# Gated scan, ternary feed-forward and chunked linear attention layers on two sequences

A Trainium2 kernel in Tile, and a series of changes to it. Each change is traced through the code, then its result is given.

The kernel keeps the residual `x_sb` in SBUF and runs a gated scan with a ternary-weight feed-forward in `front`, then a chunked linear attention, then the feed-forward again. Attention walks 32 steps, two batches by sixteen chunks of 128 rows; each step builds `uT` and `oT` in PSUM from running sums (`inter`) and in-chunk products (`intra`), with `Seven` and `ffn_in` using seven-product matrix multiplication. PE, DVE, Activation and Pool run in the order of the code under `tc.manual_schedule`, and semaphores derived from tile accesses order the engines among each other. The feed-forward weights are parked in DRAM by `ffn_weights_away` and reloaded into the slots of `wk`, `wk_t`, `wv` and `wv_t` near the end of attention, where `Last` starts the final feed-forward.

## The inputs

The reference program's inputs, by name, type and shape:

~~~text
L0_attn_a_x: float32 [2, 2048, 256]
L0_attn_a_gamma: float32 [256]
L0_attn_a_w_qkva: float32 [768, 256]
L0_attn_b_W_q: float32 [256, 1024]
L0_attn_b_W_k: float32 [256, 1024]
L0_attn_b_W_v: float32 [256, 1024]
L0_attn_b_W_o: float32 [1024, 256]
L0_ffn_W1: float32 [1024, 256]
L0_ffn_b1: float32 [1024]
L0_ffn_W2: float32 [256, 1024]
L0_ffn_b2: float32 [256]
~~~

## The kernel

This version passes the check below. Parts that the changes do not touch are left out, as marked.

~~~python
from contextlib import ExitStack
import concourse.bass as bass
import concourse.tile as tile
from concourse import mybir
from concourse.masks import make_identity, make_upper_triangular
from concourse._compat import with_exitstack
FP = mybir.dt.float32
AF = mybir.ActivationFunctionType
ALU = mybir.AluOpType
AX = mybir.AxisListType
P = 128
B, T, D = 2, 2048, 256
ND = D // P
FF = 4 * D
NF = FF // P
H, DK = 16, 64
NPR = H * DK // P
NCH = B * T // P
CPB = T // P
BC = 4
BT = BC * P
NBLK = T // BT
CH = 64
SQ = 32
NQ = P // SQ
HF, HB, HD, HK = NF // 2, BT // 2, D // 2, H * DK // 2
LN_EPS = 1e-5
RMS_EPS = 1e-12
# ... lines 29 to 44 left out
):
# ... lines 46 to 48 left out
    const = ctx.enter_context(tc.tile_pool(name="const", bufs=1))
    psum_pool = ctx.enter_context(tc.tile_pool(name="psum", bufs=1, space=bass.MemoryType.PSUM))
    rings = {"ps": list(range(8))}
    def bank(shape, name, tag="ps"):
        ring = rings[tag]
        ring.append(ring.pop(0))
        return psum_pool.tile(shape, FP, tag=f"bank{ring[-1]}", bufs=1, name=name)
    def three_rings():
        order = rings["ps"]
        rings.update(ps=order[:4], uT=order[4:6], oT=order[6:])
    x_sb = const.tile([P, NCH, D], FP, name="x_sb")
    b1_sb = const.tile([P, NF], FP, name="b1_sb")
    b2_sb = const.tile([P, D], FP, name="b2_sb")
    wq = const.tile([P, ND, H * DK], FP, tag="wq", name="wq")
    wk = const.tile([P, ND, H * DK], FP, tag="wk", name="wk")
    wv = const.tile([P, ND, H * DK], FP, tag="wv", name="wv")
    wo = const.tile([P, NPR, D], FP, name="wo")
    ident = const.tile([P, P], FP, name="ident")
    mask2 = const.tile([P, CH], FP, name="mask2")
    mhalf = const.tile([P, BC], FP, name="mhalf")
    wq_t = const.tile([P, 3, HK], FP, tag="wq_t", name="wq_t")
    wk_t = const.tile([P, 3, HK], FP, tag="wk_t", name="wk_t")
    wv_t = const.tile([P, 3, HK], FP, tag="wv_t", name="wv_t")
    norm_pool = ctx.enter_context(tc.tile_pool(name="norm", bufs=2))
    front_ctx = ctx.enter_context(ExitStack())
    early = front_ctx.enter_context(tc.tile_pool(name="early", bufs=1))
    wqkva = early.tile([P, ND, 3 * D], FP, name="wqkva")
    gam = early.tile([P, ND], FP, name="gam")
    w1 = early.tile([P, ND, FF], FP, name="w1")
    w2 = early.tile([P, NF, D], FP, name="w2")
    w1_s = early.tile([P, 3, HF * P], FP, name="w1_s")
    w2_t3 = early.tile([P, 3, HF, HD], FP, name="w2_t3")
    dram = ctx.enter_context(tc.tile_pool(name="dram", bufs=1, space=bass.MemoryType.DRAM))
    blocks = [b * CPB + k * BC for k in range(NBLK) for b in range(B)]
    def rows(ap, g0, n):
        return ap[g0 * P : (g0 + n) * P, :].rearrange("(c p) d -> p c d", p=P)
    for c in range(BC):
# ... lines 86 to 101 left out
    mask = early.tile([P, P], FP, name="mask")
# ... lines 103 to 110 left out
    ones = early.tile([P, P], FP, name="ones")
# ... lines 112 to 115 left out
    def chunks(g0, n=BC):
        return list(range(g0, g0 + n))
    def norm_stats(pool, cs, rms=False, bias=False, between=None):
        n, g0 = len(cs), cs[0]
        st = pool.tile([P, BC, 6], FP, tag="st", name=f"st{g0}")
        mv = pool.tile([P, BC, 2], FP, tag="mv", name=f"mv{g0}")
        rs = pool.tile([P, BC], FP, tag="rs", name=f"rs{g0}")
# ... lines 123 to 136 left out
        if bias:
            nb = pool.tile([P, BC], FP, tag="nb", name=f"nb{g0}")
# ... lines 139 to 141 left out
    def norm_rows(pool, cs, stats, xn=None, **kw):
        mv, rs, nb = stats
        if xn is None:
            xn = pool.tile([P, len(cs), D], FP, tag="xn", name=f"xn{cs[0]}", **kw)
        for c, g in enumerate(cs):
            if nb is None:
                nc.vector.tensor_scalar(
                    xn[:, c, :], x_sb[:, g, :], mv[:, c, 0:1], rs[:, c : c + 1],
                    ALU.subtract, ALU.mult,
                )
            else:
                nc.scalar.activation(
                    xn[:, c, :], x_sb[:, g, :], AF.Identity,
                    bias=nb[:, c : c + 1], scale=rs[:, c : c + 1],
                )
        return xn
    def norm_turned(pool, cs, xn, rms=False, xnT=None, **kw):
        n, g0 = len(cs), cs[0]
        if xnT is None:
            xnT = pool.tile([P, ND, n * P], FP, tag="xnT", name=f"xnT{g0}", **kw)
        if not rms and ND * n * P <= 512:
            pt = bank([P, ND, n * P], f"pt{g0}")
            for d in range(ND):
                for c in range(n):
                    nc.tensor.transpose(
                        pt[:, d, c * P : (c + 1) * P], xn[:, c, d * P : (d + 1) * P], ident
                    )
            nc.scalar.copy(xnT, pt)
            return xnT
        xn = xn if isinstance(xn, list) else [xn]
        m = n // len(xn)
        for d in range(ND):
            pt = bank([P, n * P], f"pt{g0}_{d}")
            for c in range(n):
                nc.tensor.transpose(
                    pt[:, c * P : (c + 1) * P], xn[c // m][:, c % m, d * P : (d + 1) * P], ident
                )
            if rms:
                nc.scalar.activation(xnT[:, d, :], pt, AF.Copy, scale=gam[:, d : d + 1])
            else:
                nc.scalar.copy(xnT[:, d, :], pt)
        return xnT
    def ternary_sum(pool, w, name, on_vector):
        wf = w.rearrange("p c e -> p (c e)")
        n = wf.shape[1] // D
        part = pool.tile([P, n], FP, tag="part", name=f"part_{name}")
# ... lines 188 to 192 left out
        for k in range(n):
            size = pool.tile([P, D], FP, tag="abs", name=f"abs_{name}{k}")
            nc.scalar.activation(size, wf[:, k * D : (k + 1) * D], AF.Abs, accum_out=part[:, k : k + 1])
        return part
    def ternary_total(pool, part, name):
        tot = pool.tile([P, 1], FP, tag="tot", name=f"tot_{name}")
        nc.vector.tensor_reduce(tot, part, AX.X, ALU.add)
        return tot
    def ternary_scale(pool, w, tot, name):
        n = w.shape[1] * w.shape[2]
        pm = bank([P, 1], f"pm_{name}")
        nc.tensor.matmul(pm, lhsT=ones, rhs=tot, start=True, stop=True)
        hs = pool.tile([P, 1], FP, tag="hs", name=f"hs_{name}")
        nc.vector.tensor_scalar(hs, pm, 1.0 / (P * n), 1e-8, ALU.mult, ALU.max)
        nc.vector.tensor_scalar_mul(hs, hs, 0.5)
        nhs = pool.tile([P, 1], FP, tag="nhs", name=f"nhs_{name}")
        nc.vector.tensor_scalar_mul(nhs, hs, -1.0)
        return hs, nhs
    def ternary_part(pool, w, scale, part, name):
        hs, nhs = scale
        n = w.shape[1] * w.shape[2] // 4
        wf = w.rearrange("p c e -> p (c e)")[:, part * n : (part + 1) * n]
        t = pool.tile([P, n], FP, tag="t", name=f"t_{name}{part}")
        nc.vector.scalar_tensor_tensor(t, wf, hs, wf, ALU.is_gt, ALU.subtract)
        nc.vector.scalar_tensor_tensor(t, wf, nhs, t, ALU.is_lt, ALU.subtract)
        nc.gpsimd.tensor_tensor(wf, wf, t, ALU.subtract)
    def scan_part(pool, g0, n, xnT, e, last, between=None):
        nt = n * P
        ps = []
        for part in (2, 1, 0):
            pq = bank([P, BT], f"pq{g0}_{e}_{part}")
            col = part * D + e * P
            for d in range(ND):
                nc.tensor.matmul(
# ... lines 227 to 229 left out
            ps.append(pq[:, :nt])
            if part == 2 and between:
                between()
        pa, pkv, pq = ps
        a = pool.tile([P, BT], FP, tag="a", name=f"a{g0}_{e}")
        nc.scalar.activation(a[:, :nt], pa, AF.Sigmoid)
        sc = pool.tile([P, BT], FP, tag="sc", name=f"sc{g0}_{e}")
        nc.vector.tensor_tensor_scan(sc[:, :nt], a[:, :nt], pkv, last.get(e, 0.0), ALU.mult, ALU.add)
        end = pool.tile([P, 1], FP, tag="end", bufs=6, name=f"end{g0}_{e}")
        nc.gpsimd.tensor_copy(end, sc[:, nt - 1 : nt])
        last[e] = end
        y = pool.tile([P, BT], FP, tag="y", name=f"y{g0}_{e}")
        nc.vector.tensor_tensor(y[:, :nt], sc[:, :nt], pq, ALU.mult)
        return y
    def scan_add(g0, n, ys):
        for e, y in enumerate(ys):
            py = bank([P, BC, P], f"py{g0}_{e}")
            for c in range(n):
                nc.tensor.transpose(py[:, c, :], y[:, c * P : (c + 1) * P], ident)
            xs = x_sb[:, g0 : g0 + n, e * P : (e + 1) * P]
            nc.vector.tensor_tensor(xs, xs, py[:, :n, :], ALU.add)
    def ffn_weights_in():
        lo, hi = slice(0, HF * P), slice(HF * P, FF)
        A11, A12, A21, A22 = w1[:, 0, lo], w1[:, 1, lo], w1[:, 0, hi], w1[:, 1, hi]
        S1, S2, S3, S4 = w1_s[:, 0, :], w1_s[:, 1, :], A21, w1_s[:, 2, :]
        nc.gpsimd.tensor_tensor(S1, A21, A22, ALU.add)
        nc.gpsimd.tensor_tensor(S2, S1, A11, ALU.subtract)
        nc.gpsimd.tensor_tensor(S3, A11, A21, ALU.subtract)
        nc.gpsimd.tensor_tensor(S4, A12, S2, ALU.subtract)
    def ffn_weights_out(first):
        lo, hi = slice(0, HF), slice(HF, NF)
        l, r = slice(0, HD), slice(HD, D)
        B11, B12, B21, B22 = w2[:, lo, l], w2[:, lo, r], w2[:, hi, l], w2[:, hi, r]
        T1, T2, T3, T4 = w2_t3[:, 0], w2_t3[:, 1], B12, w2_t3[:, 2]
        if first:
            nc.gpsimd.tensor_tensor(T1, B12, B11, ALU.subtract)
        else:
            nc.gpsimd.tensor_tensor(T2, B22, T1, ALU.subtract)
            nc.gpsimd.tensor_tensor(T3, B22, B12, ALU.subtract)
            nc.gpsimd.tensor_tensor(T4, B21, T2, ALU.subtract)
    kept = {}
    def ffn_weights_away():
        for nm, w in (("w1", w1), ("w1_s", w1_s), ("w2", w2), ("w2_t3", w2_t3)):
            kept[nm] = dram.tile(w.shape, FP, tag=f"d{nm}", name=f"d{nm}")
            nc.sync.dma_start(out=kept[nm], in_=w)
    def ffn_weights_back(nm, tag):
        w = const.tile(kept[nm].shape, FP, tag=tag, name=f"{nm}_back")
        nc.scalar.dma_start(out=w, in_=kept[nm])
        return w
    def weights_kv(w, t):
        l, r = slice(0, HK), slice(HK, H * DK)
        B11, B12, B21, B22 = w[:, 0, l], w[:, 0, r], w[:, 1, l], w[:, 1, r]
        T1, T2, T3, T4 = t[:, 0, :], t[:, 1, :], B12, t[:, 2, :]
        nc.gpsimd.tensor_tensor(T1, B12, B11, ALU.subtract)
        nc.gpsimd.tensor_tensor(T2, B22, T1, ALU.subtract)
        nc.gpsimd.tensor_tensor(T3, B22, B12, ALU.subtract)
        nc.gpsimd.tensor_tensor(T4, B21, T2, ALU.subtract)
    def ffn_rows(pool, g0, xnT, ts=None):
        if ts is None:
            t = pool.tile([P, 4, HB], FP, tag="xT", bufs=1, name=f"xT{g0}")
            ts = [t[:, i, :] for i in range(4)]
        l, r = slice(0, HB), slice(HB, BT)
        B11, B12, B21, B22 = xnT[:, 0, l], xnT[:, 0, r], xnT[:, 1, l], xnT[:, 1, r]
        T1, T2, T3, T4 = ts
        nc.gpsimd.tensor_tensor(T1, B12, B11, ALU.subtract)
        nc.gpsimd.tensor_tensor(T2, B22, T1, ALU.subtract)
        nc.gpsimd.tensor_tensor(T3, B22, B12, ALU.subtract)
        nc.gpsimd.tensor_tensor(T4, B21, T2, ALU.subtract)
        return xnT, ts
    def ffn_in(g0, rhs, hT, tags=("ps", "ps", "ps"), apart=False):
        xnT, (T1, T2, T3, T4) = rhs
        l, r = slice(0, HB), slice(HB, BT)
        lo, hi = slice(0, HF * P), slice(HF * P, FF)
        A11, A12, S3, A22 = w1[:, 0, lo], w1[:, 1, lo], w1[:, 0, hi], w1[:, 1, hi]
        S1, S2, S4 = w1_s[:, 0, :], w1_s[:, 1, :], w1_s[:, 2, :]
        B11, B21, B22 = xnT[:, 0, l], xnT[:, 1, l], xnT[:, 1, r]
        X, Y, Z = {}, {}, {}
        def product(at, a, name, tag, A, Bm):
            new = a not in at
            if new:
                at[a] = bank([P, 2, HB], f"h{name}{g0}_{a}", tag)
            for j in range(2):
                f = 2 * a + j
                nc.tensor.matmul(
                    at[a][:, j, :], lhsT=A[:, f * P : (f + 1) * P], rhs=Bm,
                    start=(new and j == 0), stop=True, skip_group_check=True,
                )
        def C(i, k, a):
            return hT[a + (2 if i == 2 else 0)][:, :, l if k == 1 else r]
        def gelu(i, k, a, src=None):
            for j in range(2):
                f = 2 * a + j + (HF if i == 2 else 0)
                out = C(i, k, a)[:, j, :]
                nc.scalar.activation(
                    out, out if src is None else src[:, j, :], AF.Gelu, bias=b1_sb[:, f : f + 1]
                )
        def p1(a):
            product(X, a, "x", tags[0], A11, B11)
            nc.scalar.copy(C(1, 1, a), X[a])
            if apart:
                nc.vector.tensor_tensor(C(1, 1, a), C(1, 1, a), Y[a], ALU.add)
        def p2(a):
            product(Y, a, "y", tags[1], A12, B21)
            if apart:
                return
            nc.vector.tensor_tensor(C(1, 1, a), C(1, 1, a), Y[a], ALU.add)
            if a == 1:
                gelu(1, 1, 0)
        def p6(a):
            product(X, a, "x", tags[0], S2, T2)
            nc.scalar.copy(C(1, 2, a), X[a])
            if apart:
                gelu(1, 1, a)
            elif a == 0:
                gelu(1, 1, 1)
        def p5(a):
            product(Z, a, "z", tags[2], S1, T1)
            nc.vector.tensor_copy(C(2, 2, a), Z[a])
        def p7(a):
            product(X, a, "x", tags[0], S3, T3)
            nc.vector.tensor_tensor(C(2, 2, a), C(2, 2, a), X[a], ALU.add)
            gelu(2, 2, a)
        def p3(a):
            product(Z, a, "z", tags[2], S4, B22)
            nc.vector.tensor_tensor(C(1, 2, a), C(1, 2, a), Z[a], ALU.add)
            if a == 1 or apart:
                gelu(1, 2, a)
        def p4(a):
            product(X, a, "x", tags[0], A22, T4)
            if a == 0 and not apart:
                gelu(1, 2, a)
            gelu(2, 1, a, X[a])
# ... lines 362 to 368 left out
        for p, a in order:
            p(a)
            yield
    def ffn_out(sums, g0, hT, store=False, tags=("ps", "ps", "ps")):
        l, r = slice(0, HB), slice(HB, BT)
        A11, A12 = [h[:, :, l] for h in hT[:2]], [h[:, :, l] for h in hT[2:]]
# ... lines 375 to 380 left out
        def combine(out, a, b, op):
            for h in range(2):
                nc.vector.tensor_tensor(out[h], a[h], b[h], op)
# ... lines 384 to 396 left out
        def room():
            t = next(sums)
            return [t[:, :2, :], t[:, 2:, :]]
# ... lines 400 to 423 left out
    def hidden_sums(pool, g0):
        t = pool.tile([P, 4, HF, HB], FP, tag="hS", bufs=1, name=f"hS{g0}")
        return (t[:, i] for i in range(4))
    def ffn_bias(g0):
        xs = x_sb[:, g0 : g0 + BC, :]
        nc.gpsimd.tensor_tensor(xs, xs, b2_sb.unsqueeze(1).to_broadcast([P, BC, D]), ALU.add)
    def hidden(pool, g0):
        t = pool.tile([P, NF, BT], FP, tag="hT", bufs=1, name=f"hT{g0}")
        return [t[:, 2 * i : 2 * i + 2, :] for i in range(NF // 2)]
    def run(steps, n=None):
        for _ in steps if n is None else zip(range(n), steps):
            pass
    def front(scan_pool, ffn_pool, tern_pool, then, later):
        last = [{} for _ in range(B)]
        units = [(blocks[0], 2), (blocks[0] + 2, 2)] + [(g0, BC) for g0 in blocks[1:]]
        st, xn, xnT, ys, fst, fn = {}, {}, {}, {}, {}, {}
        def s_(u, bias=True, between=None):
            g0, n = units[u]
            st[u] = norm_stats(scan_pool, chunks(g0, n), rms=True, bias=bias, between=between)
        def r_(u):
            xn[u] = norm_rows(scan_pool, chunks(*units[u]), st.pop(u))
        def t_(u):
            xnT[u] = norm_turned(scan_pool, chunks(*units[u]), xn.pop(u), rms=True)
        def q_(u, e, between=None):
            g0, n = units[u]
            ys.setdefault(u, []).append(scan_part(scan_pool, g0, n, xnT[u], e, last[g0 // CPB], between))
        def a_(u):
            scan_add(*units[u], ys.pop(u))
        def fs_(i):
            fst[i] = norm_stats(ffn_pool, chunks(blocks[i]), bias=True)
        def fr_(i):
            fn[i] = norm_rows(ffn_pool, chunks(blocks[i]), fst.pop(i), bufs=1)
        def ft_(i):
            fn[i] = norm_turned(ffn_pool, chunks(blocks[i]), fn[i], bufs=1)
        def fw_(i):
            fn[i] = ffn_rows(ffn_pool, blocks[i], fn[i])
        def tern(w, scale, part):
            ternary_part(tern_pool, w, scale, part, "w1" if w is w1 else "w2")
        scales = {}
        def quarters_1():
            scales[1] = ternary_scale(tern_pool, w1, tot1, "w1")
            tern(w1, scales[1], 0)
            tern(w1, scales[1], 1)
        def quarters_2():
            scales[2] = ternary_scale(tern_pool, w2, tot2, "w2")
            tern(w2, scales[2], 0)
# ... lines 470 to 527 left out
            def middle():
                run(steps, 3)
                if u < len(units):
                    a_(u)
            def outputs():
                run(steps, 2)
                if i + 1 < len(blocks):
                    fr_(i + 1)
                else:
                    then[1]()
                if i > 0 and u + 1 < len(units):
                    r_(u + 1)
                run(steps, 2)
            def rest():
                nonlocal steps
                middle()
                run(steps)
                steps = ffn_out(hidden_sums(ffn_pool, g0), g0, hT)
                outputs()
# ... lines 547 to 573 left out
    def attention(keep, pool, state, last):
        halves = [slice(0, CH), slice(CH, P)]
        def feats(h, p):
            return slice(p * P + h * DK, p * P + (h + 1) * DK)
# ... lines 578 to 581 left out
        def pair_sums(n):
            x = pairs[n]
            S = pool.tile([P, 4, P], FP, tag="S", bufs=1, name=f"S{n}")
            l, r = slice(0, P), slice(P, 2 * P)
            x11, x12, x21, x22 = x[:, 0, l], x[:, 1, l], x[:, 0, r], x[:, 1, r]
            for o, a, b_, op in (
                (S[:, 0, :], x21, x22, ALU.add), (S[:, 1, :], S[:, 0, :], x11, ALU.subtract),
                (S[:, 2, :], x11, x21, ALU.subtract), (S[:, 3, :], x12, S[:, 1, :], ALU.subtract),
            ):
                nc.gpsimd.tensor_tensor(o, a, b_, op)
            pairs[n] = x, S
        class Seven:
# ... lines 594 to 607 left out
            def take(self):
                shape = [P, NPR, P] if self.nm == "qT" else [P, H * DK]
                bufs = 3 if self.nm == "kN" else 4
                o = [keep.tile(shape, FP, tag=self.nm, bufs=bufs, name=f"{self.nm}{b}_{self.n}") for b in range(B)]
                for b in range(B):
                    d[B * self.n + b][self.nm] = o[b]
                if self.nm == "qT":
                    lo, hi = slice(0, NPR // 2), slice(NPR // 2, NPR)
                    self.C = {11: o[0][:, lo, :], 12: o[0][:, hi, :], 21: o[1][:, lo, :], 22: o[1][:, hi, :]}
                else:
                    lo, hi = slice(0, HK), slice(HK, 2 * HK)
                    self.C = {11: o[0][:, lo], 12: o[0][:, hi], 21: o[1][:, lo], 22: o[1][:, hi]}
            def product(self, at, i, tag=None):
                new = tag is not None
                shape = [P, NPR // 2, P] if self.nm == "qT" else [P, HK]
# ... lines 623 to 635 left out
            def add(self, c, at):
                nc.vector.tensor_tensor(self.C[c], self.C[c], getattr(self, at), ALU.add)
            def go(self, *which):
                for i in which:
                    if i == 2:
                        self.product("Y", 2, "ps")
                    elif i == 1:
                        self.take()
                        self.product("X", 1, self.tag)
                        act(self.C[11], self.X)
                    elif i == 0:
                        self.add(11, "Y")
                    elif i == 5:
                        self.product("Z", 5, self.tag)
                        act(self.C[22], self.Z)
                    elif i == 6:
                        self.product("X", 6)
                        act(self.C[12], self.X)
                    elif i == 7:
                        self.product("X", 7)
                        self.add(22, "X")
                    elif i == 3:
                        self.product("Z", 3)
                        self.add(12, "Z")
                    elif i == 4:
                        self.product("X", 4)
                        act(self.C[21], self.X)
        def turned(src, s, nm, tag):
            b, n = steps[s]
            t = pool.tile([P, NPR, P], FP, tag=tag, bufs=2, name=f"{nm}{b}_{n}")
            for g in range(2):
                pt = bank([P, 4, P], f"h{nm}{b}_{n}_{g}")
                for j in range(4):
                    nc.tensor.transpose(pt[:, j, :], src(4 * g + j), ident)
                nc.vector.tensor_copy(t[:, 4 * g : 4 * g + 4, :], pt)
            d[s][nm] = t
        mask8 = mask2.unsqueeze(1).to_broadcast([P, NPR, CH])
        def products(s, left, nm):
            b, n = steps[s]
            banks = [bank([P, NPR, CH], f"h{nm}{b}_{n}_{h}") for h in range(2)]
            for p in range(NPR):
                for c in range(2):
                    for h in range(2):
                        nc.tensor.matmul(
                            banks[h][halves[c], p, :], lhsT=d[s][left][halves[h], p, halves[c]],
                            rhs=d[s]["qT"][halves[h], p, halves[c]], start=True, stop=True,
                        )
            d[s][nm] = pool.tile([P, 2, NPR, CH], FP, tag=nm, bufs=1, name=f"{nm}{b}_{n}")
            for h in range(2):
                nc.vector.tensor_tensor(d[s][nm][:, h], banks[h], mask8, ALU.mult)
        def inter(s, sums, nm):
            b, n = steps[s]
            banks = [bank([P, NPR, CH], f"h{nm}{b}_{n}_{c}", nm) for c in range(2)]
            for p in range(NPR):
                for c in range(2):
                    if d[s][sums][c] is None:
                        continue
                    for h in range(2):
                        nc.tensor.matmul(
                            banks[c][halves[h ^ c], p, :], lhsT=d[s][sums][c][halves[h], p, :],
                            rhs=d[s]["qT"][halves[h], p, halves[c]],
                            start=(p == 0), stop=False, skip_group_check=True,
                        )
            d[s][nm + "b"] = banks
        def intra(s, sums, nat, pm, nm):
            b, n = steps[s]
            banks = d[s][nm + "b"]
            for p in range(NPR):
                for c in range(2):
                    for h in range(2):
                        nc.tensor.matmul(
                            banks[c][halves[h ^ c], p, :], lhsT=d[s][nat][halves[c], feats(h, p)],
                            rhs=d[s][pm][halves[c], h, p, :],
                            start=(d[s][sums][c] is None and p == 0), stop=True,
                            skip_group_check=True,
                        )
        def evict(s, nm, copy=act):
            b, n = steps[s]
            banks = d[s][nm + "b"]
            t = pool.tile([P, NPR, P], FP, tag=nm, bufs=2 if nm == "uT" else 1, name=f"{nm}{b}_{n}")
            copy(t[:, :, halves[0]], banks[0])
            for h in range(2):
                copy(t[halves[h], :, halves[1]], banks[1][halves[h ^ 1], :, :])
            d[s][nm] = t
        def update(s, left, right, sums):
            b, n = steps[s]
            prev = before.get((b, sums))
            last = n == CPB - 1
            banks = [bank([P, NPR, DK], f"h{sums}{b}_{n}_{c}") for c in range(1 if last else 2)]
            for p in range(NPR):
                for c in range(len(banks)):
                    for h in range(2):
                        nc.tensor.matmul(
                            banks[c][halves[h], p, :], lhsT=d[s][left][halves[c], feats(h, p)],
                            rhs=d[s][right][halves[c], feats(h, p)], start=True, stop=True,
                        )
            d[s][sums] = [prev]
            for c in range(len(banks)):
                t = state.tile([P, NPR, DK], FP, tag=f"{sums}{b}", bufs=3, name=f"{sums}{b}_{n}_{c}")
                if prev is None:
                    nc.vector.tensor_copy(t, banks[c])
                else:
                    nc.vector.tensor_tensor(t, prev, banks[c], ALU.add)
                d[s][sums].append(t)
                prev = t
            before[b, sums] = prev
        def outward(s, half):
            b, n = steps[s]
            if half == 0:
                d[s]["y"] = bank([P, D], f"hy{b}_{n}")
            py = d[s]["y"]
            for p in range(half * NPR // 2, (half + 1) * NPR // 2):
                nc.tensor.matmul(
                    py, lhsT=d[s]["oT"][:, p, :], rhs=wo[:, p, :],
                    start=(p == 0), stop=(p == NPR - 1),
                )
            if half == 1:
                xs = x_sb[:, b * CPB + n, :]
                nc.vector.tensor_tensor(xs, xs, py, ALU.add)
                d[s].clear()
        def turn_squares(s, nm, src):
            b, n = steps[s]
            sq = pool.tile([P, NQ, SQ, NPR], FP, tag="sq", bufs=2, name=f"s{nm}{b}_{n}")
            nc.vector.transpose(sq.rearrange("p b j q -> p b q j"), src)
            dr = dram.tile([NQ, SQ, NQ, SQ * NPR], FP, tag=f"d{nm}", bufs=3, name=f"d{nm}{b}_{n}")
            nc.sync.dma_start(out=dr.rearrange("a i b c -> (a i) b c"), in_=sq.rearrange("p b j q -> p b (j q)"))
            d[s]["d" + nm] = dr
        def turn_rows(s, nm):
            b, n = steps[s]
            raw = pool.tile([P, P, NPR], FP, tag="raw", bufs=2, name=f"r{nm}{b}_{n}")
            for b_ in range(NQ):
                nc.sync.dma_start(
                    out=raw[b_ * SQ : (b_ + 1) * SQ].rearrange("i (a j) q -> i a (j q)", a=NQ),
                    in_=d[s]["d" + nm][:, :, b_, :].rearrange("a i c -> i a c"),
                )
            d[s]["r" + nm] = raw
        def turn_end(s, nm):
            b, n = steps[s]
            t = pool.tile([P, NPR, P], FP, tag=nm, bufs=1, name=f"{nm}{b}_{n}")
            act(t, d[s]["r" + nm].rearrange("p t q -> p q t"))
            d[s][nm] = t
        def keys_out(s):
            turn_squares(s, "kT", d[s]["kN"].rearrange("t (q b i) -> t b q i", q=NPR, b=NQ))
        def units_out(s):
            turn_squares(s, "uN", d[s]["uT"].rearrange("f q (b i) -> f b q i", b=NQ))
        def units_end(s):
            turn_end(s, "uN")
            d[s]["uN"] = d[s]["uN"].rearrange("p a e -> p (a e)")
        def units(s):
            uT = d[s]["uT"]
            turned(lambda p: uT[:, p, :], s, "uN", "raw")
            d[s]["uN"] = d[s]["uN"].rearrange("p a e -> p (a e)")
        NS = len(steps)
        pair_sums(0)
        stats = norm_stats(norm_pool, pair(1), bias=True)
        k, q = Seven(0, "kN", "uT"), Seven(0, "qT", "oT")
        k.go(2, 1)
        q.go(2, 1)
        k.go(0, 5, 6)
        q.go(0, 5, 6)
        xn = norm_rows(norm_pool, pair(1), stats)
        k.go(7, 3)
        keys_out(0)
        turn_rows(0, "kT")
        q.go(7)
        k.go(4)
        q.go(3, 4)
        v = Seven(0, "vN", "oT")
        v.go(2, 1)
        v.go(0, 5, 6)
        update(0, "kN", "kN", "S")
        v.go(7, 3)
        keys_out(1)
        turn_end(0, "kT")
        for s in range(NS):
            first, n = s % 2 == 0, s // 2
            more = n + 1 < CPB
            inter(s, "S", "uT")
            products(s, "kT", "p1")
            if first and n + 2 < CPB:
                stats = norm_stats(norm_pool, pair(n + 2), bias=True)
            elif s == NS - 4:
                last.stats()
            elif s == NS - 2:
                last.second_stats()
            if s == 0:
                v.go(4)
                pairs[1] = norm_turned(norm_pool, pair(1), xn, bufs=1)
                pair_sums(1)
            if s % 2 == 1 and more:
                q, v = Seven(n + 1, "qT", "uT"), Seven(n + 1, "vN", "oT")
            if s == 1:
                q.go(2)
                v.go(2)
                keys_out(s + 1)
            elif s % 2 == 1 and s + 1 < NS:
                keys_out(s + 1)
            if s == 2:
                k = Seven(n + 1, "kN", "uT")
                k.go(2)
            if first and s > 0:
                units_end(s - 1)
            if s >= 3:
                outward(s - 3, 1)
            intra(s, "S", "kN", "p1", "uT")
            if s >= 2:
                intra(s - 2, "M", "vN", "p2", "oT")
            if s + 1 < NS:
                turn_rows(s + 1, "kT")
            evict(s, "uT")
            if not more:
                if s >= 2:
                    evict(s - 2, "oT")
                last.begin(first)
                fill = last.fill
                fill(2)
                if not first:
                    units_end(s - 1)
                    units(s)
                fill(2)
            elif first:
                if s != 2:
                    k = Seven(n + 1, "kN", "uT")
                    k.go(2)
                k.go(1)
                if s >= 2:
                    evict(s - 2, "oT")
                k.go(0, 5)
            else:
                if s >= 2:
                    evict(s - 2, "oT", dve)
                units_end(s - 1)
                units_out(s)
                turn_rows(s, "uN")
                if s > 1:
                    q.go(2)
                    v.go(2)
                q.go(1)
                v.go(1)
                q.go(0, 5)
                v.go(0, 5)
                q.go(6)
                v.go(6)
            if s == NS - 4:
                last.rows()
            elif s == NS - 1:
                last.second_rows()
            if s + 1 < NS:
                update(s + 1, "kN", "kN", "S")
            if s >= 1:
                update(s - 1, "uN", "vN", "M")
            if s == NS - 1:
                update(s, "uN", "vN", "M")
            elif first:
                units_out(s)
            if not more:
                fill(2)
            elif first:
                k.go(6, 3, 7)
            else:
                v.go(7)
                q.go(7)
                v.go(3, 4)
                q.go(3)
            if s + 1 < NS:
                turn_end(s + 1, "kT")
            if s >= 1:
                inter(s - 1, "M", "oT")
                products(s - 1, "uT", "p2")
            if not more:
                fill(1)
            elif first:
                k.go(4)
                if n + 2 < CPB:
                    xn = norm_rows(norm_pool, pair(n + 2), stats)
            else:
                q.go(4)
            if not first and s + 2 < NS:
                keys_out(s + 2)
            if first:
                turn_rows(s, "uN")
            if not first and n + 2 < CPB:
                pairs[n + 2] = norm_turned(norm_pool, pair(n + 2), xn, bufs=1)
                pair_sums(n + 2)
            elif s == NS - 3:
                last.turned()
            if s == NS - 4:
                last.weights("w1")
            elif s == NS - 3:
                last.weights("w2")
            if s >= 2:
                outward(s - 2, 0)
        last.out()
        outward(NS - 3, 1)
        intra(NS - 2, "M", "vN", "p2", "oT")
        evict(NS - 2, "oT")
        last.out()
        inter(NS - 1, "M", "oT")
        products(NS - 1, "uT", "p2")
        outward(NS - 2, 0)
        outward(NS - 2, 1)
        intra(NS - 1, "M", "vN", "p2", "oT")
        evict(NS - 1, "oT")
        last.out()
        outward(NS - 1, 0)
        outward(NS - 1, 1)
    pairs = {}
    def pair(n):
        return [b * CPB + n for b in range(B)]
    def attention_stats():
        pairs[0] = norm_stats(norm_pool, pair(0), bias=True)
    def attention_rows():
        pairs[0] = norm_rows(norm_pool, pair(0), pairs[0])
    def attention_turned():
        pairs[0] = norm_turned(norm_pool, pair(0), pairs[0], bufs=1)
    class Last:
        g0 = blocks[0]
        def __init__(self, keep, pool):
            self.keep, self.pool = keep, pool
        def room(self, tag, shape, name):
            return self.keep.tile(shape, FP, tag=tag, bufs=3 if tag == "kN" else 4, name=f"{name}{self.g0}")
        def stats(self, g0=None):
            g0 = self.g0 if g0 is None else g0
            self.st = [norm_stats(norm_pool, chunks(g0 + c, 2), bias=True) for c in (0, 2)]
        def rows(self, g0=None):
            g0 = self.g0 if g0 is None else g0
            self.xn = [norm_rows(norm_pool, chunks(g0 + c, 2), st) for c, st in zip((0, 2), self.st)]
        def second_stats(self):
            self.stats(blocks[1])
        def second_rows(self):
            self.rows(blocks[1])
        def turned(self):
            xnT = self.room("qT", [P, ND, BT], "xnT")
            norm_turned(None, chunks(self.g0), self.xn, xnT=xnT)
            ts = const.tile([P, 4, HB], FP, tag="wq_t", name="xT_last")
            self.rhs = ffn_rows(None, self.g0, xnT, [ts[:, i, :] for i in range(4)])
            ffn_bias(self.g0)
        def weights(self, nm):
            nonlocal w1, w1_s, w2, w2_t3
            if nm == "w1":
                w1, w1_s = ffn_weights_back("w1", "wk"), ffn_weights_back("w1_s", "wk_t")
            else:
                w2, w2_t3 = ffn_weights_back("w2", "wv"), ffn_weights_back("w2_t3", "wv_t")
        def begin(self, first):
            if first:
                self.hT = [None] * 4
                self.steps = ffn_in(self.g0, self.rhs, self.hT, ("uT", "ps", "uT"), apart=True)
            for i in range(2):
                at = 2 * i + (0 if first else 1)
                self.hT[at] = self.room("kN" if first else "vN", [P, 2, BT], f"hT{at}_")
        def fill(self, n):
            run(self.steps, n)
        def out(self):
            if not hasattr(self, "outs"):
                sums = (self.room(tag, [P, HF, HB], f"hS{i}_") for i, tag in enumerate(("qT", "qT", "kN", "vN")))
                self.outs = ffn_out(sums, self.g0, self.hT, True, ("uT", "ps", "oT"))
            run(self.outs, 1)
    by_hand = {
        mybir.EngineType.PE, mybir.EngineType.DVE, mybir.EngineType.Activation, mybir.EngineType.Pool,
    }
    with (
        tc.tile_pool(name="scan", bufs=2) as scan_pool,
        tc.tile_pool(name="ffn1", bufs=2) as ffn_pool,
        tc.tile_pool(name="tern", bufs=2) as tern_pool,
        tc.manual_schedule(engines=by_hand),
    ):
        warm = bank([P, P], "warm")
        for _ in range(12):
            nc.tensor.matmul(warm, lhsT=ones, rhs=ones, start=True, stop=True)
        table = scan_pool.tile([P, 1], FP, tag="table", name="table")
        nc.scalar.activation(table, ones[:, :1], AF.Sigmoid)
        front(
            scan_pool, ffn_pool, tern_pool, (attention_stats, attention_rows, attention_turned),
            [(lambda w=w, t=t: weights_kv(w, t)) for w, t in ((wk, wk_t), (wq, wq_t), (wv, wv_t))],
        )
    front_ctx.close()
    three_rings()
    with tc.tile_pool(name="keep", bufs=3) as keep_pool:
        with (
            tc.tile_pool(name="attn", bufs=1) as attn_pool,
            tc.tile_pool(name="state", bufs=1) as state_pool,
            tc.manual_schedule(engines=by_hand),
        ):
            last = Last(keep_pool, attn_pool)
            attention(keep_pool, attn_pool, state_pool, last)
        with tc.tile_pool(name="ffn2", bufs=1) as ffn_pool, tc.manual_schedule(engines=by_hand):
            tags = ("uT", "ps", "oT")
            steps = last.outs
            for i, g0 in enumerate(blocks):
                more = i + 1 < len(blocks)
                if more:
                    g1 = blocks[i + 1]
                if i > 0:
                    hT = hidden(ffn_pool, g0)
                    steps = ffn_in(g0, rhs, hT, tags)
                    run(steps, 4)
                    if more:
                        st = norm_stats(ffn_pool, chunks(g1), bias=True)
                    run(steps)
                    steps = ffn_out(hidden_sums(ffn_pool, g0), g0, hT, True, tags)
                    run(steps, 1)
                    if more:
                        xn = norm_rows(ffn_pool, chunks(g1), st)
                else:
                    xn = last.xn
                run(steps, 4 if i > 0 else 2)
                if more:
                    rhs = ffn_rows(ffn_pool, g1, norm_turned(ffn_pool, chunks(g1), xn))
                    ffn_bias(g1)
                run(steps)
def kernel(**inputs):
    import numpy as _np
# ... lines 1048 to 1051 left out
    def given(name):
        return _np.asarray(inputs[name])
# ... lines 1054 to 1068 left out
    for name, a in laid_out.items():
        a = _np.ascontiguousarray(a)
        arrays[f"in_{name}_dram"] = a
        args.append(nc.dram_tensor(f"in_{name}_dram", a.shape, _mybir.dt.from_np(a.dtype), kind="ExternalInput").ap())
    out = nc.dram_tensor("out_0_dram", (B, T, D), _mybir.dt.float32, kind="ExternalOutput").ap()
# ... lines 1074 to 1078 left out
~~~

## The check

Each version is built for the chip and then run in the instruction-level simulator with its race detector on. The run must end, and the outputs must be finite and agree with the reference within bounds. A version can fail by a data race (a PSUM bank conflict among them), a semaphore race, a deadlock, NaN or inf, wrong values, a read of memory that it has not written, or a refusal by the build. The simulator fills memory that was never written with NaN and refuses most reads of bytes that still belong to an earlier tile. Tile gives a tile its slot at its first write; tiles of one tag take their slots in the order in which the code first writes them, while other ready work may be reordered; a deadlock over slots is found when the kernel is built.

## Change 1, to the kernel above

~~~diff
--- before.py
+++ after.py
@@ -272,10 +272,13 @@
         for nm, w in (("w1", w1), ("w1_s", w1_s), ("w2", w2), ("w2_t3", w2_t3)):
             kept[nm] = dram.tile(w.shape, FP, tag=f"d{nm}", name=f"d{nm}")
             nc.sync.dma_start(out=kept[nm], in_=w)
-    def ffn_weights_back(nm, tag):
-        w = const.tile(kept[nm].shape, FP, tag=tag, name=f"{nm}_back")
-        nc.scalar.dma_start(out=w, in_=kept[nm])
-        return w
+    def ffn_weights_back(w):
+        for nm, t in w.items():
+            flat = "p c e -> p (c e)" if len(t.shape) == 3 else "p c f e -> p (c f e)"
+            t, k = t.rearrange(flat), kept[nm].rearrange(flat)
+            for c in range(0, t.shape[1], 2 * D):
+                nc.scalar.dma_start(out=t[:, c : c + 2 * D], in_=k[:, c : c + 2 * D])
+                yield
     def weights_kv(w, t):
         l, r = slice(0, HK), slice(HK, H * DK)
         B11, B12, B21, B22 = w[:, 0, l], w[:, 0, r], w[:, 1, l], w[:, 1, r]
@@ -833,8 +836,9 @@
             if s == 2:
                 k = Seven(n + 1, "kN", "uT")
                 k.go(2)
-            if first and s > 0:
+            if s > 0 and (first or not more):
                 units_end(s - 1)
+            last.part()
             if s >= 3:
                 outward(s - 3, 1)
             intra(s, "S", "kN", "p1", "uT")
@@ -850,7 +854,6 @@
                 fill = last.fill
                 fill(2)
                 if not first:
-                    units_end(s - 1)
                     units(s)
                 fill(2)
             elif first:
@@ -876,9 +879,8 @@
                 v.go(0, 5)
                 q.go(6)
                 v.go(6)
-            if s == NS - 4:
-                last.rows()
-            elif s == NS - 1:
+            last.part()
+            if s == NS - 1:
                 last.second_rows()
             if s + 1 < NS:
                 update(s + 1, "kN", "kN", "S")
@@ -886,8 +888,8 @@
                 update(s - 1, "uN", "vN", "M")
             if s == NS - 1:
                 update(s, "uN", "vN", "M")
-            elif first:
-                units_out(s)
+            if first and not more:
+                turn_end(s + 1, "kT")
             if not more:
                 fill(2)
             elif first:
@@ -897,7 +899,10 @@
                 q.go(7)
                 v.go(3, 4)
                 q.go(3)
-            if s + 1 < NS:
+            last.part()
+            if first:
+                units_out(s)
+            if more:
                 turn_end(s + 1, "kT")
             if s >= 1:
                 inter(s - 1, "M", "oT")
@@ -908,6 +913,8 @@
                 k.go(4)
                 if n + 2 < CPB:
                     xn = norm_rows(norm_pool, pair(n + 2), stats)
+                else:
+                    last.rows()
             else:
                 q.go(4)
             if not first and s + 2 < NS:
@@ -920,9 +927,11 @@
             elif s == NS - 3:
                 last.turned()
             if s == NS - 4:
-                last.weights("w1")
+                last.weights(True)
             elif s == NS - 3:
-                last.weights("w2")
+                last.part(None)
+                last.weights(False)
+            last.part()
             if s >= 2:
                 outward(s - 2, 0)
         last.out()
@@ -970,12 +979,18 @@
             ts = const.tile([P, 4, HB], FP, tag="wq_t", name="xT_last")
             self.rhs = ffn_rows(None, self.g0, xnT, [ts[:, i, :] for i in range(4)])
             ffn_bias(self.g0)
-        def weights(self, nm):
+        def weights(self, one):
             nonlocal w1, w1_s, w2, w2_t3
-            if nm == "w1":
-                w1, w1_s = ffn_weights_back("w1", "wk"), ffn_weights_back("w1_s", "wk_t")
+            pairs = (("w1", "wk"), ("w1_s", "wk_t")) if one else (("w2", "wv"), ("w2_t3", "wv_t"))
+            w = {nm: const.tile(kept[nm].shape, FP, tag=tag, name=f"{nm}_back") for nm, tag in pairs}
+            if one:
+                w1, w1_s = w.values()
             else:
-                w2, w2_t3 = ffn_weights_back("w2", "wv"), ffn_weights_back("w2_t3", "wv_t")
+                w2, w2_t3 = w.values()
+            self.parts = ffn_weights_back(w)
+        def part(self, n=1):
+            if hasattr(self, "parts"):
+                run(self.parts, n)
         def begin(self, first):
             if first:
                 self.hT = [None] * 4
~~~

The change splits each weight reload into column pieces that `last.part()` issues one at a time across the last steps, and moves calls of `units_end`, `units_out`, `turn_end` and `last.rows` within the step. Two things are to be checked: whether every piece of `w1`, `w1_s`, `w2` and `w2_t3` is issued before `ffn_in` or `ffn_out` reads it, and whether the slots of `raw` and `xn` still free in order.

`ffn_weights_back` moves 512 columns at a time: four pieces for `w1`, three for `w1_s`, and likewise seven for `w2` with `w2_t3`. With `NS` = 32, step 28 issues piece 1, three `last.part()` calls in step 29 issue pieces 2 to 4, and `last.part(None)` issues 5 to 7. `last.begin` starts `ffn_in` in step 30, behind all seven. The second set gets one piece in step 29, four in step 30 and two in step 31; `last.out()` follows the loop. Every read has its write ahead of it.

`raw` has two slots. In even steps from 2 on `units_end(s - 1)` reads before `turn_rows(s + 1, "kT")` writes, and `turn_end(s + 1, "kT")` reads before `turn_rows(s, "uN")`. In odd steps through 29, two tiles are held until `units_end(s - 1)` frees one for `turn_rows(s, "uN")`. Step 31 runs `units_end(s - 1)` before `units(s)`.

For `xn`, pair 15 is turned in step 27, `last.rows()` fills both slots in step 28, `last.turned()` reads them in step 29, and `last.second_rows()` writes in step 31. No slot waits on later code.

Verdict: it passes the check.

Result: the version passed the check.

## Change 2, to the kernel above

~~~diff
--- before.py
+++ after.py
@@ -709,13 +709,13 @@
                             start=(d[s][sums][c] is None and p == 0), stop=True,
                             skip_group_check=True,
                         )
-        def evict(s, nm, copy=act):
+        def evict(s, nm):
             b, n = steps[s]
             banks = d[s][nm + "b"]
             t = pool.tile([P, NPR, P], FP, tag=nm, bufs=2 if nm == "uT" else 1, name=f"{nm}{b}_{n}")
-            copy(t[:, :, halves[0]], banks[0])
+            act(t[:, :, halves[0]], banks[0])
             for h in range(2):
-                copy(t[halves[h], :, halves[1]], banks[1][halves[h ^ 1], :, :])
+                act(t[halves[h], :, halves[1]], banks[1][halves[h ^ 1], :, :])
             d[s][nm] = t
         def update(s, left, right, sums):
             b, n = steps[s]
@@ -833,8 +833,6 @@
             if s == 2:
                 k = Seven(n + 1, "kN", "uT")
                 k.go(2)
-            if first and s > 0:
-                units_end(s - 1)
             if s >= 3:
                 outward(s - 3, 1)
             intra(s, "S", "kN", "p1", "uT")
@@ -849,8 +847,8 @@
                 last.begin(first)
                 fill = last.fill
                 fill(2)
+                units_end(s - 1)
                 if not first:
-                    units_end(s - 1)
                     units(s)
                 fill(2)
             elif first:
@@ -860,23 +858,25 @@
                 k.go(1)
                 if s >= 2:
                     evict(s - 2, "oT")
+                    units_end(s - 1)
                 k.go(0, 5)
             else:
                 if s >= 2:
-                    evict(s - 2, "oT", dve)
-                units_end(s - 1)
-                units_out(s)
-                turn_rows(s, "uN")
+                    evict(s - 2, "oT")
                 if s > 1:
                     q.go(2)
                     v.go(2)
                 q.go(1)
                 v.go(1)
                 q.go(0, 5)
+                units_out(s)
                 v.go(0, 5)
                 q.go(6)
                 v.go(6)
-            if s == NS - 4:
+                units_end(s - 1)
+            if first and n + 2 < CPB:
+                xn = norm_rows(norm_pool, pair(n + 2), stats)
+            elif s == NS - 4:
                 last.rows()
             elif s == NS - 1:
                 last.second_rows()
@@ -891,7 +891,7 @@
             if not more:
                 fill(2)
             elif first:
-                k.go(6, 3, 7)
+                k.go(6, 7, 3)
             else:
                 v.go(7)
                 q.go(7)
@@ -906,13 +906,11 @@
                 fill(1)
             elif first:
                 k.go(4)
-                if n + 2 < CPB:
-                    xn = norm_rows(norm_pool, pair(n + 2), stats)
             else:
                 q.go(4)
             if not first and s + 2 < NS:
                 keys_out(s + 2)
-            if first:
+            if s + 1 < NS:
                 turn_rows(s, "uN")
             if not first and n + 2 < CPB:
                 pairs[n + 2] = norm_turned(norm_pool, pair(n + 2), xn, bufs=1)
@@ -928,10 +926,10 @@
         last.out()
         outward(NS - 3, 1)
         intra(NS - 2, "M", "vN", "p2", "oT")
+        products(NS - 1, "uT", "p2")
         evict(NS - 2, "oT")
         last.out()
         inter(NS - 1, "M", "oT")
-        products(NS - 1, "uT", "p2")
         outward(NS - 2, 0)
         outward(NS - 2, 1)
         intra(NS - 1, "M", "vN", "p2", "oT")
~~~

The change puts all `evict` copies on `act`, moves `units_end`, `units_out`, `turn_rows` and `norm_rows` within the step, swaps products 7 and 3 of `k`, and issues the final `products` earlier. Two things are to be checked: whether each `raw` and `uN` tile is read before its slot's next writer needs it, and whether the earlier `products(NS - 1, "uT", "p2")` finds free `ps` banks and its `p2` slot.

In steps 1 to 30, `turn_rows(s + 1, "kT")` shares the two `raw` slots with the rows of step s - 1, and `units_end(s - 1)` and `turn_end(s + 1, "kT")` read both before `turn_rows(s, "uN")`. The `uN` tile is read by `update(s - 1, "uN", "vN", "M")` in the step that writes it. In the epilogue `intra(NS - 2, ...)` reads the old `p2` before the moved `products`, and `outward(NS - 3, 1)` has emptied its `ps` bank. Neither place decides.

The `oT` banks do. `inter` writes `banks[c][halves[h ^ c], p, :]` from stationary rows `halves[h]`; `intra` writes the same partitions from rows `halves[c]`. For c = 0, h = 1 these are rows 64 and 0, both into partitions 64 to 127.

The wait of `intra(NS - 1, ...)` on `p2` covers PE only through `products`, which now precedes `inter(NS - 1, "M", "oT")`. The `outward` matmuls between them return nothing to PE. The Trainium skill's PSUM page says writes from different row tiles of one tiling mode into one bank and quadrant at the same time collide.

Verdict: it fails with a data race.

Result: the version failed with a data race.

~~~text
PsumBankConflict: PSUM bank conflict (core 0): PE WRITE(hoT1_15_0_14318) and the earlier PE WRITE(hoT1_15_0_14318) both use PSUM bank 4, partitions 64-95, and nothing orders them: the earlier instruction is PE instruction #10044 and engine PE is only synchronized with PE instructions through #10006. PSUM collision: two Tensor Engine matmuls from different row tiles (stationary operands at SBUF partitions 64 and 0, tiling mode 64x64) write the same PSUM bank quadrant (partitions 64-127 and 64-127) without ordering. The PE array runs different row tiles of one tiling mode concurrently; on trn2 this is NRT error 1004 (PSUM_COLLISION) at 4 or more fp32 columns per matmul and silently wrong sums at 1-2 columns. Order the two with a semaphore wait, or put them on different banks. (neuron-cc's scheduler fences such pairs, in a pass concourse does not run; Tile serializes the accesses to each PSUM bank.)
[cut]
~~~

## Change 3, on top of change 1

~~~diff
--- before.py
+++ after.py
@@ -929,7 +929,7 @@
             if s == NS - 4:
                 last.weights(True)
             elif s == NS - 3:
-                last.part(None)
+                last.part(2)
                 last.weights(False)
             last.part()
             if s >= 2:
~~~

The change issues two pieces of the first weight reload, in place of all that remain, just before `last.weights(False)` replaces `self.parts`. Two things are to be checked: whether the calls of `last.part` up to that point issue every piece of `w1` and `w1_s` that `ffn_in` reads, and whether the later calls issue every piece of `w2` and `w2_t3` before `last.out()`.

The first reload has seven pieces of 512 columns, issued in the order of the dictionary: four of `w1`, then three of `w1_s`. `run` with a count draws no more than that many from the generator. With `NS` = 32, step 28 ends with piece 1, and the three `last.part()` calls of step 29 issue pieces 2, 3 and 4, which completes `w1`. `last.part(2)` issues pieces 5 and 6, and `last.weights(False)` then replaces `self.parts`. Piece 7 is lost.

Piece 7 is columns 1024 to 1535 of `w1_s`, that is `w1_s[:, 2, :]`, which `ffn_in` names `S4` and `p3` multiplies by `B22`. The reloaded tile has taken the slot of `wk_t`, and this third of it still holds the `T4` that `weights_kv` wrote there. `p3` thus reads bytes that belong to the earlier tile; a chip would compute with the wrong weights.

The second reload gets one piece in step 29, four in step 30 and two in step 31, so all seven precede `last.out()`. That place holds, but the read of `S4` is refused.

Verdict: it reads memory that it has not written, or goes out of bounds.

Result: the version read memory that it had not written, or went out of bounds.

~~~text
RuntimeError: Attempt to read data for sbuf tensor w1_s_back_13149 (id: 868) accessed memory that's potentially conflicting with
  - wk_t_72 (line 70, id: 17)
~~~

## Change 4, on top of change 1

~~~diff
--- before.py
+++ after.py
@@ -879,8 +879,9 @@
                 v.go(0, 5)
                 q.go(6)
                 v.go(6)
-            last.part()
-            if s == NS - 1:
+            if s == NS - 4:
+                last.rows()
+            elif s == NS - 1:
                 last.second_rows()
             if s + 1 < NS:
                 update(s + 1, "kN", "kN", "S")
~~~

The change replaces the `last.part()` that follows the product calls with a call of `last.rows()` at step `NS - 4`, leaving the later `last.rows()` of that step in place. Two things are to be checked: whether the remaining `last.part` calls issue every piece of `w2` and `w2_t3` before `last.out()`, and whether running `last.rows()` twice leaves the two `xn` slots and `self.xn` right for `last.turned()`.

Three `last.part()` calls remain in each step: after `units_end`, before `units_out(s)` and at the end. With `NS` = 32, step 28 issues piece 1 of the first reload, step 29 issues 2 and 3, and `last.part(None)` issues 4 to 7, all before `ffn_in` starts in step 30. The second reload gets one piece at the end of step 29, three in step 30 and three in step 31. That is 7 of 7, the last at the end of the loop body, and `last.out()` comes after the loop.

In step 28 the first `last.rows()` writes two `xn` tiles, into slots whose earlier tiles were turned by step 27. Nothing reads these two, so each is released once its `nc.scalar.activation` writes finish. The second call then takes both slots on the same engine and rebinds `self.xn`.

Its inputs are unchanged: no `norm_stats` runs between the calls, the next being `last.second_stats()` in step 30, and no line between them writes chunks 0 to 3 of `x_sb`. `last.turned()` in step 29 reads the second pair, with the right values.

Verdict: it passes the check.

Result: the version passed the check.

## Change 5, on top of change 1

~~~diff
--- before.py
+++ after.py
@@ -927,11 +927,9 @@
             elif s == NS - 3:
                 last.turned()
             if s == NS - 4:
-                last.weights(True)
+                last.weights("w1")
             elif s == NS - 3:
-                last.part(None)
-                last.weights(False)
-            last.part()
+                last.weights("w2")
             if s >= 2:
                 outward(s - 2, 0)
         last.out()
~~~

The change passes the strings "w1" and "w2" to `last.weights` in place of `True` and `False`, and drops `last.part(None)` and the `last.part()` at the end of the step. Two things are to be checked: whether `last.weights("w2")` rebinds `w2` and `w2_t3` to reloaded tiles before `ffn_out` reads them, and whether every piece of `w1` and `w1_s` is issued before `ffn_in` reads it.

The strings "w1" and "w2" are both true, so `one` holds in both calls. `last.weights("w2")` picks `("w1", "wk"), ("w1_s", "wk_t")` again, and `w2` and `w2_t3` still name tiles of `early`, closed by `front_ctx.close()`. Per partition, the large `const` tiles take 82 KiB, `xn` and `xnT` 6, `keep` 44, the printed `attn` tags 46 and `state` 24. With these 14 KiB that makes 216, above the roughly 208 usable by the Trainium skill's SBUF page, so attention tiles must lie over them.

A tile is released after all its accessors. For `w2` these now include the `ffn_out` matmuls of `last.out()`. An attention tile over it waits for that release; the attention matmuls that need the tile wait for it; and PE's hand order puts the `last.out()` matmuls behind them. The circle is closed while building.

There is a second fault: the restarted load of `w1` and `w1_s` gets three pieces in step 30 and three in step 31, six of seven, so `S4` is never written. The seven products of step 30, for which `last.begin` has made only `hT[0]` and `hT[2]`, read `w1_s`, while the first piece of that tile, which gives it its slot, comes in step 31.

Verdict: it deadlocks.

Result: the version deadlocked.

~~~text
DeadlockException: Deadlock detected!
  line 1087, in kernel: with _tile.TileContext(nc) as tc:
~~~
